# A change to a kernel

A Trainium2 kernel in raw Bass. Each change is traced through the code before it is run; then its result is given, and at the end why.

## The inputs

The reference program's inputs, by name, type and shape:

~~~text
x: float32 [6250, 128]
src: int32 [200000]
dst: int32 [200000]
edge_attr_64: float32 [200000, 64]
L0_gnn_W_e: float32 [64, 128]
L0_gnn_b_e: float32 [128]
L0_gnn_eps: float32 [1]
L0_gnn_W1: float32 [128, 256]
L0_gnn_b1: float32 [256]
L0_gnn_gamma: float32 [256]
L0_gnn_beta: float32 [256]
L0_gnn_W2: float32 [256, 128]
L0_gnn_b2: float32 [128]
L1_gnn_W0: float32 [128, 128]
L1_gnn_b0: float32 [128]
L1_gnn_W1: float32 [128, 128]
L1_gnn_b1: float32 [128]
L1_gnn_W2: float32 [128, 128]
L1_gnn_b2: float32 [128]
~~~

## The kernel

This version passes the check below. Parts that the changes do not touch are left out, as marked.

~~~python
from contextlib import ExitStack
import concourse.bass as bass
from concourse import mybir
F32 = mybir.dt.float32
F32R = mybir.dt.float32r
BF16 = mybir.dt.bfloat16
F16 = mybir.dt.float16
U8 = mybir.dt.uint8
I32 = mybir.dt.int32
ALU = mybir.AluOpType
ACT = mybir.ActivationFunctionType
AX_X = mybir.AxisListType.X
P = 128
J = 8
GE = P * J
W = 72
R = 4
D = 10
XB = 5
RB = 16
RE = 3
RING = 5
SLOTS = 4
TC = J + 2
FLAG_STEP = 20
PC = 7
CB = 50
BY_DVE = 4
WIDE = 2
TOP12 = -4096
MAGIC = 12582912.0
FREE_COL = 500
IN_TABLE = "the tables hold offsets of these banks and blocks, made from node numbers below N"
def cdiv(a, b):
    return -(-a // b)
def build(nc, E, x_flat, x_rows, x_cols, src_slots, src_chunks, dst_rows, dst_slots, dst_chunks, edge_cols, we_rows, par_cols,
          w1_rows, w2_rows, wg_rows, b2_row, out):
    N, F = out.shape
    FE = edge_cols.shape[1]
    H = w1_rows.shape[1]
    NT = cdiv(N, P)
    NP = NT * P
    NL = N - (NT - 1) * P
    KW = cdiv(N, W)
    NA = max(NP, KW * W) + W
    G = cdiv(E, GE)
    GF = E // GE
    REST = E - GF * GE
    TP = REST // J
    G1 = G - P
    CH = G * J
    NCHK = cdiv(E, P)
    HC = NT * D
    NBLK = N // D
    PIECES = NT // PC
    NCB = cdiv(NBLK, CB)
    LASTC = (NBLK - CB * (NCB - 1)) * D
    NB = cdiv(N, 512)
# ... lines 59 to 62 left out
    hws = nc.dram_tensor("hws_scratch", (NP, F), F32)
    x1s = nc.dram_tensor("x1_spill", (NP, F), F32)
    tscr = nc.dram_tensor("table_scratch", (2 * P, 5 * J), I32)
    adj = nc.dram_tensor("adjacency", (P, NBLK + 8, HC), U8)
    with ExitStack() as ctx:
        def sb(name, shape, dt=F32):
            return ctx.enter_context(nc.sbuf_tensor(name, shape, dt))
        def sem(name):
            return ctx.enter_context(nc.semaphore(name))
        def here():
            return cdiv(nc.sbuf_base, 32) * 32
# ... lines 74 to 90 left out
        flag_i = sb("flag_i", [1, 2], I32)
        csum = sb("csum", [P, 2, NCB * PIECES])
        dinv_c = sb("dinv_c", [P, NT])
        stats = sb("stats", [P, NT, 6])
        stat2 = sb("stat2", [P, 2, NB, 6])
        mv = sb("mv", [P, NT, 2])
        rstd = sb("rstd", [P, NT])
        shift = sb("shift", [P, NT])
        bn = sb("bn", [P, 2, 4])
        gmm = sb("gmm", [P, 2, 3])
        blocks = sb("blocks", [P, 2, TC + J])
        cid = sb("cid", [P, 2, TC])
        over = sb("over", [P, 2, TC])
        small = sb("small", [P, 3, 2, J])
        fin = sb("fin", [P, 2, J])
        back = sb("back", [P, 2, J])
        tenth = sb("tenth", [P, 2, 2, J])
        fifth = sb("fifth", [P, 2, J])
        odd = sb("odd", [P, 2, J])
        bank = sb("bank", [P, 4, 2, J])
        wrap = sb("wrap", [P, 4, 2, J])
        basei = sb("basei", [1, G], I32)
        dead_at = here()
        iota_c = sb("iota_c", [P, 2 * HC], F16)
        idx = sb("idx", [P, G, J], I32)
        rel = sb("rel", [P, G, J])
        key = sb("key", [P, CH])
        low2 = sb("low2", [P, CH], F16)
        tab = sb("tab", [3, G * 2 * J], I32)
        work = sb("work", [P, 8160])
        xn_at = here()
        xn = sb("xn", [P, NT, F])
        dead_end = nc.sbuf_base
        acc_at = here()
        acc = sb("acc", [P, 2, NA])
        z_at = here()
        z = sb("z", [P, 2, NP])
        hT = z[:, 0, :]
        dinv_r = acc[:, 1, 0:NP]
        zf = z[:, :, :].rearrange("p a n -> p (a n)")
        gath = work[:, 0:R * J * F].rearrange("p (r j f) -> p r j f", r=R, j=J)
        eaT = work[:, 4096:4096 + RE * J * P].rearrange("p (r j e) -> p r j e", r=RE, j=J)
        onehot = sb("onehot", [P, 2, J, W])
        dst_r = zf[:, 0:2 * TC * P].rearrange("p (t c e) -> p t c e", t=2, c=TC).bitcast(I32)
        dst_c = zf[:, 2560:2560 + CH].bitcast(I32)
        src_c = zf[:, 4128:4128 + CH].bitcast(I32)
        dst_s = zf[:, 5696:5696 + CH].rearrange("p (g j) -> p g j", j=J).bitcast(I32)
        raw_q = zf[:, 7264:7264 + CH]
        raw_hi = zf[:, 8832:8832 + CH].bitcast(I32)
        diag = zf[:, 10400:10400 + 2 * P].rearrange("p (t e) -> p t e", t=2)
        tabi = zf[:, 10656:10656 + 10 * J].rearrange("p (t k) -> p t k", t=2).bitcast(I32)
        hot = zf[:, 0:RB * HC].bitcast(BF16).rearrange("p (r n) -> p r n", r=RB)
        lows = zf[:, RB * HC:RB * HC + 2 * J * P // 2].bitcast(BF16).rearrange("p (s q n) -> p s q n", s=2, q=J)
        full_at = 4096 + RE * J * P
        full = work[:, full_at:full_at + SLOTS * HC // 2].bitcast(U8).rearrange("p (s n) -> p s n", s=SLOTS)
        wide_at = dead_at
        rowt_at = cdiv(wide_at + WIDE * PC * CB * D * 4, 32) * 32
        halves_at = rowt_at + 2 * 2 * 2048
        halves = nc.alloc_sbuf_tensor_at("halves", [P, 2, NT, F], F32R, offset=halves_at)
        rowt = nc.alloc_sbuf_tensor_at("rowt", [P, 2, 512], F32, offset=rowt_at)
        cut = nc.alloc_sbuf_tensor_at("cut", [P, 2, 512], F32, offset=rowt_at + 4096)
        wide = nc.alloc_sbuf_tensor_at("wide", [P, WIDE, PC, CB * D], F32R, offset=wide_at)
        counts = [nc.alloc_sbuf_tensor_at(f"counts{i}", [P, CB, HC], U8, offset=at)
                  for i, at in enumerate((acc_at, z_at + NP * 4))]
        x1b = z[:, 1, :].rearrange("p (t f) -> p t f", t=NT)
        assert halves_at + 2 * NT * F * 4 <= dead_end and CB * HC <= NP * 4
        psE0 = ctx.enter_context(nc.psum_tensor("psE0", [P, J, P], F32))
        psA = ctx.enter_context(nc.psum_tensor("psA", [P, 5, 512], F32))
        psS = ctx.enter_context(nc.psum_tensor("psS", [P, 512], F32))
        psT0 = psA[:, 4, :]
        psE = [psE0, psA[:, 0:2, :].rearrange("p b (a e) -> p (b a) e", e=P)]
        psT = [psT0, psA[:, 2, :]]
        ring = psA[:, :, :].rearrange("p b n -> p (b n)")
        win = psS[:, 0:2 * W].rearrange("p (a w) -> p a w", a=2)
        x_in = sem("x_in")
        idx_in = sem("idx_in")
        cols_in = sem("cols_in")
        dst_in = sem("dst_in")
        slots_in = sem("slots_in")
        chunks_in = sem("chunks_in")
        we_in = sem("we_in")
        cols_par_in = sem("cols_par_in")
        base_ok = sem("base_ok")
        base_mm = sem("base_mm")
        par_in = sem("par_in")
        const_ok = sem("const_ok")
        passed = sem("passed")
        step = sem("step")
        ident_ok = sem("ident_ok")
        eps_ok = sem("eps_ok")
        bad_ok = sem("bad_ok")
        low_ok = sem("low_ok")
        rel_ok = sem("rel_ok")
        col_mm = sem("col_mm")
        agg0_ok = sem("agg0_ok")
        deg0_ok = sem("deg0_ok")
        tab_ok = sem("tab_ok")
        tab_out = sem("tab_out")
        tab_in = sem("tab_in")
        ea_in = [sem(f"ea_in{i}") for i in range(RE)]
        rows_in = [sem(f"rows_in{i}") for i in range(R)]
        edge_mm = sem("edge_mm")
        sum_ok = sem("sum_ok")
        msg_ok = sem("msg_ok")
        hot_ok = sem("hot_ok")
        win_mm = sem("win_mm")
        win_added = sem("win_added")
        chunk_ok = sem("chunk_ok")
        chunk_mm = sem("chunk_mm")
        evac_ok = sem("evac_ok")
        stored = [sem(f"stored{i}") for i in range(SLOTS)]
        mlp_mm = sem("mlp_mm")
        z_ok = sem("z_ok")
        bn_ok = sem("bn_ok")
        y_ok = sem("y_ok")
        o_mm = sem("o_mm")
        o_ok = sem("o_ok")
        x1_ok = sem("x1_ok")
        x1_out = sem("x1_out")
        x1_back = sem("x1_back")
        ln_stat = sem("ln_stat")
        ln_var = sem("ln_var")
        ln_dev = sem("ln_dev")
        ln_inv = sem("ln_inv")
        ln_ok = sem("ln_ok")
        bias_ok = sem("bias_ok")
        dev_c = sem("dev_c")
        dev_r = sem("dev_r")
        inv_r = sem("inv_r")
        var_ok = sem("var_ok")
        dev_ok = sem("dev_ok")
        col_ok = sem("col_ok")
        root_ok = sem("root_ok")
        t_mm = sem("t_mm")
        t_ok = sem("t_ok")
        over_ok = sem("over_ok")
        over_mm = sem("over_mm")
        flag_ok = sem("flag_ok")
        a_in = [sem(f"a_in{k}") for k in range(2)]
        wide_ve = sem("wide_ve")
        wide_act = sem("wide_act")
        wide_used = sem("wide_used")
        wide_used2 = sem("wide_used2")
        d_cut = sem("d_cut")
        d_high = sem("d_high")
        d_hw = sem("d_hw")
        d_taken = sem("d_taken")
        d_split = sem("d_split")
        d_mm = sem("d_mm")
        d_out = sem("d_out")
        d_h = sem("d_h")
        f_mm = sem("f_mm")
        f_ok = sem("f_ok")
        out_in = sem("out_in")
        N_CONST = 8
        N_PAR = 4
        POOLE = [mybir.EngineType.Pool]
        SPE = [mybir.EngineType.SP]
        ACTE = [mybir.EngineType.Activation]
        PEE = [mybir.EngineType.PE]
        DVEE = [mybir.EngineType.DVE]
        STEP_E, STEP_O, STEP_C, STEP_V, STEP_S = range(5)
        def number(engines, ap, low, high):
            return nc.values_load(ap, engines=engines, min_val=low, max_val=high,
                                  skip_runtime_bounds_check_because=IN_TABLE)
        def numbers(engines, ap, low, high):
            return nc.values_load_multi_w_load_instructions(ap, engines=engines, min_val=low, max_val=high,
                                                            skip_runtime_bounds_check_because=IN_TABLE)[1]
        def apart(eng):
            eng.sem_inc(passed, 1)
        def either(eng, engines, k, general_path):
            eng.wait_ge(flag_ok, k + 1)
            general = number(engines, flag_i[0:1, k:k + 1], 0, 1)
            with eng.If(general):
                general_path(eng)
            with eng.Else():
                apart(eng)
        def size(g):
            return P if g < GF else TP
        def unit(lay, b, c):
            return (lay * NCB + b) * PIECES + c
        def alone(q):
            return WIDE <= q % (NCB * PIECES) < PIECES
        def shares_ve(q):
            return sum(not alone(k) for k in range(q + 1))
        def ready_after(c):
            return min((PC * c + PC - 1) // 4 + 1, NB4 - 1)
        def blocks_in(b):
            return min(CB, NBLK - CB * b)
        def widen(q, b, t0, t1):
            nb = blocks_in(b)
            to = wide[:, q % WIDE, t0:t1, 0:nb * D].rearrange("p a (k d) -> p a k d", d=D)
            c = q % PIECES
            fro = counts[b_slot(q)][:, 0:nb, D * (PC * c + t0):D * (PC * c + t1)].rearrange("p k (a d) -> p a k d", d=D)
            return to, fro
        def b_slot(q):
            return (q // PIECES) % 2
        def load_ea(sp, g):
            if g >= RE:
                sp.wait_ge(edge_mm, g - RE + 1)
            sp.dma_start(eaT[0:FE, g % RE, :, :], edge_cols[g, :, :, :]).then_inc(ea_in[g % RE], 16)
# ... lines 292 to 299 left out
        def general_index_loads(sp, sems, with_src):
            sp.dma_start(g_dst, dst_slots[:, :, :]).then_inc(sems["dst"], 16)
            if with_src:
                sp.dma_start(idx[:, :, :], src_slots[:, :, :]).then_inc(sems["idx"], 16)
        def general_groups(eng, body):
            with eng.Fori(0, GF) as g:
                body(g, P)
            body(GF, TP)
        def general_stage(act, sems, at, g, n):
            act.wait_ge(sems["done"], at * KW + g * KW + 1)
            act.activation(g_stage[0:n, :], idx[0:n, bass.ds(g, 1), :].rearrange("p a j -> p (a j)"), ACT.Copy
                           ).then_inc(sems["stage"], 1)
        def general_gather(gp, sems, table, at, g, n):
            gp.wait_ge(sems["stage"], at + g + 1)
            apart(gp)
            for j in range(J):
                gp.indirect_dma_start(g_rows[0:n, j, :], None, table, bass.IndirectOffsetOnAxis(ap=g_stage[0:n, j:j + 1], axis=0)
                                      ).then_inc(sems["rows"], 16)
        def general_window_mm(pe, sems, at, g, n, degrees):
            with pe.Fori(0, KW) as k:
                pe.wait_ge(sems["hot"], at * KW + g * KW + k + 1)
                pe.wait_ge(sems["done"], at * KW + g * KW + k + 1)
                for j in range(J):
                    mm = pe.matmul(psS[:, 0:W], g_rows[0:n, j, :], onehot[0:n, 0, j, :], start=(j == 0), stop=(j == J - 1))
                if degrees:
                    high = onehot[0:n, 0, :, :].bitcast(BF16).rearrange("p j (w h) -> p j w h", h=2)
                    for j in range(J):
                        mm = pe.matmul(psS[:, W:2 * W], ones_b[0:n, :], high[:, j, :, 1], start=(j == 0), stop=(j == J - 1))
                mm.then_inc(sems["mm"], 1)
# ... lines 329 to 343 left out
        def general_sum_sp(sp):
            general_index_loads(sp, sem_s, False)
            sp.wait_ge(win_added, G)
            sp.dma_start(acc[:, 0, 0:NP], x_cols[:, :]).then_inc(sem_s["cols"], 16)
            def body(g, n):
                sp.wait_ge(sem_s["done"], g * KW + 1)
                part = edge_cols[bass.ds(g, 1), :, :, :].rearrange("a k j p -> k (a j p)")
                sp.dma_start(eaT[0:FE, 0, :, :].rearrange("k j p -> k (j p)"), part).then_inc(sem_s["ea"], 16)
            general_groups(sp, body)
        def general_sum_pool(gp):
            general_groups(gp, lambda g, n: general_gather(gp, sem_s, x_flat[:, :], 0, g, n))
        def general_sum_act(act):
            def body(g, n):
                general_stage(act, sem_s, 0, g, n)
                act.wait_ge(sem_s["sum"], g + 1)
                act.activation(g_rows[0:n, :, :], g_rows[0:n, :, :], ACT.Relu).then_inc(sem_s["msg"], 1)
            general_groups(act, body)
        def general_sum_pe(pe):
            def body(g, n):
                pe.wait_ge(sem_s["ea"], 16 * g + 16)
                for j in range(J):
                    mm = pe.matmul(psE0[0:n, j, :], eaT[0:FE + 1, 0, j, 0:n], we[:, :], start=True, stop=True)
                mm.then_inc(sem_s["prod"], 1)
                pe.wait_ge(sem_s["msg"], g + 1)
                apart(pe)
                general_window_mm(pe, sem_s, 0, g, n, True)
            general_groups(pe, body)
            pe.wait_ge(sem_s["done"], G * KW + 1)
# ... lines 372 to 383 left out
            def body(g, n):
                ve.wait_ge(sem_s["rows"], 16 * J * g + 16 * J)
                ve.wait_ge(sem_s["prod"], g + 1)
                ve.tensor_tensor(g_rows[0:n, :, :], psE0[0:n, :, :], g_rows[0:n, :, :], ALU.add).then_inc(sem_s["sum"], 1)
                ve.wait_ge(sem_s["done"], g * KW + 1)
                general_window_add(ve, sem_s, 0, g, n, True)
            general_groups(ve, body)
            ve.wait_ge(sem_s["done"], G * KW + 1)
        def general_layers_sp(sp):
            general_index_loads(sp, sem_g, True)
            for lay in range(3):
                for b in range(NB4):
                    n = min(4, NT - 4 * b)
                    sp.wait_ge(sem_g["row"], lay * NB4 + (b + 1))
                    sp.dma_start(hws[4 * b * P:(4 * b + n) * P, :].rearrange("(t p) f -> p t f", p=P),
                                 xn[:, 4 * b:4 * b + n, :]).then_inc(sem_g["table"], 16)
            sp.wait_ge(sem_g["table"], 48 * NB4)
        def general_layers_pool(gp):
            for lay in range(3):
                gp.wait_ge(sem_g["table"], (lay + 1) * (16 * NB4))
                general_groups(gp, lambda g, n: general_gather(gp, sem_g, hws[:, :], lay * G, g, n))
        def general_layers_act(act):
            act.wait_ge(sem_g["idx"], 16)
            for lay in range(3):
                act.wait_ge(sem_g["acc0"], lay * NB + NB)
                general_groups(act, lambda g, n: general_stage(act, sem_g, lay * G, g, n))
                for b in range(NB):
                    n = min(512, NP - 512 * b)
                    act.wait_ge(sem_g["scaled"], lay * NB + (b + 1))
                    act.activation(hT[:, 512 * b:512 * b + n], acc[:, 0, 512 * b:512 * b + n], ACT.Relu,
                                   bias=bg[:, lay:lay + 1]).then_inc(sem_g["h"], 1)
                act.wait_ge(sem_g["h"], lay * NB + NB)
# ... lines 416 to 443 left out
                def body(g, n):
                    pe.wait_ge(sem_g["rows"], 16 * J * (lay * G) + 16 * J * g + 16 * J)
                    apart(pe)
                    general_window_mm(pe, sem_g, lay * G, g, n, False)
# ... lines 448 to 465 left out
                    if lay > 0 and b == 0:
                        ve.wait_ge(sem_g["table"], lay * 16 * NB4)
                    ve.tensor_tensor(xn[:, 4 * b:4 * b + n, :], psT[b % 2][:, 0:P * n].rearrange("p (a e) -> p a e", a=n),
                                     dinv_c[:, 4 * b:4 * b + n].unsqueeze(2).to_broadcast([P, n, F]), ALU.mult
                                     ).then_inc(sem_g["row"], 1)
                for b in range(NB):
                    n = min(512, NP - 512 * b)
                    ve.wait_ge(sem_g["self"], lay * NB + (b + 1))
                    ve.tensor_tensor(acc[:, 0, 512 * b:512 * b + n], psE[b % 2][:, 0:4, :].rearrange("p a e -> p (a e)")[:, 0:n],
                                     dinv_r[:, 512 * b:512 * b + n], ALU.mult).then_inc(sem_g["acc0"], 1)
                ve.wait_ge(sem_g["acc0"], lay * NB + NB)
                apart(ve)
                general_groups(ve, lambda g, n: general_window_add(ve, sem_g, lay * G, g, n, False))
                ve.wait_ge(sem_g["done"], (lay + 1) * G * KW + 1)
                for b in range(NB):
                    n = min(512, NP - 512 * b)
                    ve.tensor_tensor(acc[:, 0, 512 * b:512 * b + n], acc[:, 0, 512 * b:512 * b + n],
                                     dinv_r[:, 512 * b:512 * b + n], ALU.mult).then_inc(sem_g["scaled"], 1)
                ve.wait_ge(sem_g["h"], lay * NB + NB)
        block = ctx.enter_context(nc.Block())
        @block.sync
        def _(sp):
            sp.dma_start(idx[:, :, :], src_slots[:, :, :]).then_inc(idx_in, 16)
            for g in range(RE):
                load_ea(sp, g)
            sp.wait_ge(tab_ok, 1)
            sp.dma_start(tscr[:, :].rearrange("(t p) k -> p t k", p=P), tabi[:, :, :]).then_inc(tab_out, 16)
            sp.wait_ge(tab_out, 16)
            sp.dma_start(tab[0:2, :].rearrange("r (g i) -> r g i", i=2 * J),
                         tscr[0:G, 0:4 * J].rearrange("g (r i) -> r g i", i=2 * J)).then_inc(tab_in, 16)
            sp.dma_start(tab[2:3, 0:G * J].rearrange("r (g i) -> r g i", i=J),
                         tscr[0:G, 4 * J:5 * J].rearrange("g (r i) -> r g i", r=1)).then_inc(tab_in, 16)
            sp.wait_ge(tab_in, 32)
            def store(p, at):
                sp.wait_ge(evac_ok, 2 * p + 2)
                if p >= 1:
                    sp.wait_ge(stored[(p - 1) % SLOTS], 16 * ((p - 1) // SLOTS + 1))
                sp.dma_start(adj[:, bass.ds(at, 2), :].rearrange("p a n -> p (a n)"), full[:, p % SLOTS, :]
                             ).then_inc(stored[p % SLOTS], 16)
            for s in range(G):
                if s + RE < G:
                    load_ea(sp, s + RE)
                at = numbers(SPE, tab[2:3, J * s:J * s + J], 0, NBLK + 6)
                for i in range(J // 2):
                    store(J // 2 * s + i, at[2 * i])
            either(sp, SPE, 0, general_sum_sp)
            for i in range(SLOTS):
                sp.wait_ge(stored[i], 16 * ((J // 2 * G + SLOTS - 1 - i) // SLOTS))
            for lay in range(3):
                for b in range(NCB):
                    q = unit(lay, b, 0)
                    if lay == 0 and b == 0:
                        sp.wait_ge(mlp_mm, NB)
                    elif lay == 0 and b == 1:
                        for r in range(NB4):
                            n = min(4, NT - 4 * r)
                            sp.wait_ge(x1_ok, r + 1)
                            sp.dma_start(x1s[4 * r * P:(4 * r + n) * P, :].rearrange("(t p) f -> p t f", p=P),
                                         xn[:, 4 * r:4 * r + n, :]).then_inc(x1_out, 16)
                        sp.wait_ge(o_mm, NB4)
                    if q >= 2 * PIECES:
                        sp.wait_ge(wide_ve, shares_ve(q - PIECES - 1))
                        sp.wait_ge(wide_act, q - PIECES)
                    nb = blocks_in(b)
                    sp.dma_start(counts[b_slot(q)][:, 0:nb, :], adj[:, CB * b + 1:CB * b + 1 + nb, :]).then_inc(a_in[b_slot(q)], 16)
            sp.wait_ge(wide_ve, shares_ve(unit(2, NCB - 2, PIECES - 1)))
            sp.wait_ge(wide_act, unit(2, NCB - 1, 0))
            sp.dma_start(x1b[:, :, :], x1s[:, :].rearrange("(t p) f -> p t f", p=P)).then_inc(x1_back, 16)
            either(sp, SPE, 1, general_layers_sp)
            for b in range(NB4):
                n = min(4, NT - 4 * b)
                sp.wait_ge(f_ok, min(4 * (b + 1), NT))
                if b < NB4 - 1:
                    sp.dma_start(out[4 * b * P:4 * (b + 1) * P, :].rearrange("(t p) f -> p t f", p=P),
                                 x1b[:, 4 * b:4 * b + n, :]).then_inc(out_in, 16)
                else:
                    sp.dma_start(out[(NT - 1) * P:N, :], x1b[0:NL, NT - 1, :]).then_inc(out_in, 16)
            sp.wait_ge(out_in, 16 * NB4)
        @block.gpsimd
        def _(gp):
            gp.iota(iota_c[:, :], [[1, 2 * HC]], base=0, channel_multiplier=0,
                    allow_small_or_imprecise_dtypes=True).then_inc(const_ok, 1)
            gp.iota(pid[:, :], [[1, 1]], base=0, channel_multiplier=1,
                    allow_small_or_imprecise_dtypes=True).then_inc(const_ok, 1)
            gp.iota(iota_w[:, :], [[1, W]], base=0, channel_multiplier=0,
                    allow_small_or_imprecise_dtypes=True).then_inc(const_ok, 1)
            gp.iota(cid[:, :, :], [[J * P, 2], [1, TC]], base=-1, channel_multiplier=J,
                    allow_small_or_imprecise_dtypes=True).then_inc(const_ok, 1)
            gp.memset(ones[:, :], 1.0).then_inc(const_ok, 1)
            gp.memset(ones_b[:, :], 1.0).then_inc(const_ok, 1)
            gp.memset(tiny[:, :], 1e-5).then_inc(const_ok, 1)
            gp.memset(csum[:, :, :], 0.0).then_inc(const_ok, 1)
            gp.memset(acc[:, 1, :], 0.0).then_inc(deg0_ok, 1)
            gp.memset(acc[:, 0, NP:NA], 0.0).then_inc(deg0_ok, 1)
            gp.wait_ge(idx_in, 16)
            gp.wait_ge(tab_ok, 1)
            for g in range(G):
                if g >= R:
                    gp.wait_ge(win_mm, g - R + 1)
                for j in range(J):
                    gp.indirect_dma_start(gath[0:size(g), g % R, j, :], None, x_flat[:, :],
                                          bass.IndirectOffsetOnAxis(ap=idx[0:size(g), g, j:j + 1], axis=0)
                                          ).then_inc(rows_in[g % R], 16)
            either(gp, POOLE, 0, general_sum_pool)
            either(gp, POOLE, 1, general_layers_pool)
        @block.scalar
        def _(act):
            act.dma_start(dst_r[:, :, :, :].rearrange("p t c e -> p t (c e)"), dst_rows[:, :, :]).then_inc(dst_in, 16)
            act.dma_start(we[:, :], we_rows[:, :]).then_inc(we_in, 16)
            act.dma_start(par[:, :], par_cols[:, :]).then_inc(cols_par_in, 16)
            act.dma_start(dst_c, dst_chunks[:, :]).then_inc(chunks_in, 16)
            act.dma_start(src_c, src_chunks[:, :]).then_inc(chunks_in, 16)
            act.dma_start(dst_s, dst_slots[:, :, :]).then_inc(slots_in, 16)
            act.dma_start(acc[:, 0, 0:NP], x_cols[:, :]).then_inc(cols_in, 16)
            act.dma_start(w1[:, :], w1_rows[:, :]).then_inc(par_in, 16)
            act.dma_start(w2[:, :, :], w2_rows[:, :, :]).then_inc(par_in, 16)
            act.dma_start(wg[:, :, :], wg_rows[:, :, :]).then_inc(par_in, 16)
            act.dma_start(b2r[:, :], b2_row.partition_broadcast(P)).then_inc(par_in, 16)
            act.dma_start(xn[:, :, :], x_rows[:, :, :]).then_inc(x_in, 16)
            def rectify(g):
                n = size(g)
                act.wait_ge(sum_ok, g + 1)
                act.activation(gath[0:n, g % R, :, :], gath[0:n, g % R, :, :], ACT.Relu).then_inc(msg_ok, 1)
            act.wait_ge(cols_par_in, 16)
            act.activation(one_eps[:, :], par[:, 9:10], ACT.Copy, bias=1.0).then_inc(eps_ok, 1)
            act.wait_ge(eps_ok, 1)
            act.wait_ge(cols_in, 16)
            act.activation(acc[:, 0, 0:NP], acc[:, 0, 0:NP], ACT.Copy, scale=one_eps[:, 0:1]).then_inc(agg0_ok, 1)
            rectify(0)
            def evacuate(p, at0, at1):
                act.wait_ge(chunk_mm, p + 1)
                if p >= SLOTS:
                    act.wait_ge(stored[p % SLOTS], 16 * (p // SLOTS))
                for i, at in enumerate((at0, at1)):
                    act.activation(full[:, p % SLOTS, HC * i:HC * i + HC], ring[:, bass.ds(at, HC)], ACT.Copy).then_inc(evac_ok, 1)
            act.wait_ge(tab_in, 32)
            for s in range(G):
                p = J // 2 * s
                row = 2 * J * s + J
                at = numbers(ACTE, tab[1:2, row:row + J], 0, 4 * 512)
                for i in range(J // 2):
                    if i == J // 4 and s + 1 < G:
                        rectify(s + 1)
                    evacuate(p + i, at[2 * i], at[2 * i + 1])
            either(act, ACTE, 0, general_sum_act)
            for b in range(NB):
                n = min(512, N - 512 * b)
                act.wait_ge(mlp_mm, b + 1)
                for h in range(2):
                    act.activation(z[:, h, 512 * b:512 * b + n], psE[b % 2][:, 4 * h:4 * h + 4, :].rearrange(
                        "p a e -> p (a e)")[:, 0:n], ACT.Identity, bias=cols[:, h:h + 1]).then_inc(z_ok, 1)
            act.wait_ge(bn_ok, 2)
            for h in range(2):
                act.activation(bn[:, h, 2:3], bn[:, h, 1:2], ACT.Sqrt, bias=tiny[:, 0:1]).then_inc(root_ok, 1)
            act.wait_ge(col_mm, 1)
            act.activation(dinv_c[:, :], psS[:, 0:NT], ACT.Sqrt, bias=1.0).then_inc(dev_c, 1)
            def rectified_bn(b):
                n = min(512, N - 512 * b)
                for h in range(2):
                    act.activation(z[:, h, 512 * b:512 * b + n], z[:, h, 512 * b:512 * b + n], ACT.Relu,
                                   bias=bn[:, h, 3:4], scale=bn[:, h, 2:3]).then_inc(y_ok, 1)
            def deviation(b):
                n = min(4, NT - 4 * b)
                act.wait_ge(ln_var, b + 1)
                act.activation(rstd[:, 4 * b:4 * b + n], mv[:, 4 * b:4 * b + n, 1], ACT.Sqrt, bias=tiny[:, 0:1]).then_inc(ln_dev, 1)
            def normalised(b):
                n = min(4, NT - 4 * b)
                act.wait_ge(ln_inv, b + 1)
                for t in range(4 * b, 4 * b + n):
                    ins = act.activation(xn[:, t, :], xn[:, t, :], ACT.Identity, bias=shift[:, t:t + 1], scale=rstd[:, t:t + 1])
                ins.then_inc(x1_ok, 1)
            act.wait_ge(bn_ok, 3)
            for b in range(NB4 + 2):
                if b < NB:
                    rectified_bn(b)
                if 1 <= b <= NB4:
                    deviation(b - 1)
                if b >= 2:
                    normalised(b - 2)
            def root_of_degrees(b):
                n = CB * D if b < NCB - 1 else LASTC
                part = dinv_r[:, CB * D * b:CB * D * b + n]
                act.activation(part, part, ACT.Sqrt, bias=1.0).then_inc(dev_r, 1)
            def widen_act(q, b):
                act.wait_ge(a_in[b_slot(q)], 16 * (q // PIECES // 2 + 1))
                if q >= WIDE:
                    if alone(q):
                        act.wait_ge(wide_used, q - WIDE + 1)
                    act.wait_ge(wide_used2, q - WIDE + 1)
                to, fro = widen(q, b, 0 if alone(q) else BY_DVE, PC)
                if q < NCB * PIECES:
                    act.activation(to, fro, ACT.Copy, accum_out=csum[:, 1, q:q + 1]).then_inc(wide_act, 1)
                else:
                    act.activation(to, fro, ACT.Copy).then_inc(wide_act, 1)
            def high_half(lay, b):
                n = min(4, NT - 4 * b)
                act.wait_ge(d_cut, lay * NB4 + b + 1)
                if b == 0 and lay == 0:
                    act.wait_ge(x1_out, 16 * NB4)
                elif b == 0:
                    act.wait_ge(d_mm, lay * NCB)
                act.activation(halves[:, 0, 4 * b:4 * b + n, :], cut[:, b % 2, 0:P * n].rearrange("p (a e) -> p a e", a=n),
                               ACT.Copy).then_inc(d_high, 1)
            def relu_out(lay, b):
                n = CB * D if b < NCB - 1 else LASTC
                act.wait_ge(d_out, lay * NCB + (b + 1))
                act.activation(hT[:, CB * D * b:CB * D * b + n], rowt[:, b % 2, 0:n], ACT.Relu, bias=bg[:, lay:lay + 1]
                               ).then_inc(d_h, 1)
# ... lines 674 to 701 left out
            def edge_product(g, j0, j1):
                n = size(g)
                if j0 == 0:
                    pe.wait_ge(ea_in[g % RE], 16 * (g // RE + 1))
                    if g >= 1:
                        pe.wait_ge(sum_ok, g)
                for j in range(j0, j1):
                    mm = pe.matmul(psE0[0:n, j, :], eaT[0:FE + 1, g % RE, j, 0:n], we[:, :], start=True, stop=True)
                if j1 == J:
                    mm.then_inc(edge_mm, 1)
# ... lines 712 to 773 left out
            def second_product(b):
                n = min(4, NT - 4 * b)
                pe.wait_ge(y_ok, min(2 * (b + 1), 2 * NB))
                if b >= 2:
                    pe.wait_ge(o_ok, b - 1)
                for t in range(4 * b, 4 * b + n):
                    m = min(P, N - P * t)
                    for h in range(2):
                        mm = pe.matmul(psT[b % 2][0:m, P * (t % 4):P * (t % 4) + P], z[:, h, P * t:P * t + m],
                                       w2[:, h, :], start=(h == 0), stop=(h == 1))
                mm.then_inc(o_mm, 1)
            def turned_rows(b):
                n = min(4, NT - 4 * b)
                pe.wait_ge(x1_ok, b + 1)
                if b >= 2:
                    pe.wait_ge(t_ok, b - 1)
                for t in range(n):
                    mm = pe.transpose(psE[b % 2][:, t, :], xn[:, 4 * b + t, :], ident[:, :])
                mm.then_inc(t_mm, 1)
# ... lines 793 to 799 left out
            def rows_times_weights(lay, b):
                n = min(4, NT - 4 * b)
                if lay > 0:
                    pe.wait_ge(d_h, (lay - 1) * NCB + min((512 * b + P * n - 1) // (CB * D), NCB - 1) + 1)
                if b >= 2:
                    pe.wait_ge(d_taken, lay * NB4 + (b - 1))
                for t in range(n):
                    mm = pe.matmul(psT[b % 2][:, P * t:P * t + P], hT[:, P * (4 * b + t):P * (4 * b + t) + P],
                                   wg[:, lay, :], start=True, stop=True)
                mm.then_inc(d_hw, 1)
# ... lines 810 to 849 left out
            pe.matmul(psS[:, 0:1], ones[:, :], flag[:, 2:3], start=True, stop=True)
            pe.transpose(psT0[0:1, 0:P], flag[:, 0:1], ident[:, :]).then_inc(over_mm, 1)
            pe.wait_ge(d_h, 3 * NCB)
            either(pe, PEE, 1, general_layers_pe)
            for b in range(NB4):
                n = min(4, NT - 4 * b)
                if b >= 2:
                    pe.wait_ge(o_ok, NB4 + b - 1)
                for t in range(n):
                    mm = pe.transpose(psT[b % 2][:, P * t:P * t + P], hT[:, P * (4 * b + t):P * (4 * b + t) + P],
                                      ident[:, :])
                mm.then_inc(f_mm, 1)
        @block.vector
        def _(ve):
            steps = [0]
            def link(ins):
                ins.then_inc(step, 1)
                steps[0] += 1
                ve.wait_ge(step, steps[0])
            ve.wait_ge(const_ok, N_CONST)
            link(ve.tensor_scalar(ident[:, :], iota_c[:, 0:P], pid[:, 0:1], None, ALU.is_equal))
            ve.tensor_copy(ident_r[:, :], ident[:, :]).then_inc(ident_ok, 1)
            link(ve.memset(psA[:, RING - 1, :], 0.0))
            link(ve.memset(eaT[FE:FE + 1, :, :, :], 1.0))
            first, top = blocks[:, :, 0:TC], blocks[:, :, TC:TC + J]
            here_, prev, nxt = first[:, :, 1:J + 1], first[:, :, 0:J], first[:, :, 2:J + 2]
            ve.wait_ge(dst_in, 16)
            link(ve.tensor_reduce(first, dst_r, AX_X, ALU.min))
            link(ve.tensor_reduce(top, dst_r[:, :, 1:J + 1, :], AX_X, ALU.max))
            link(ve.tensor_reduce(gmm[:, :, 0], here_, AX_X, ALU.min))
            link(ve.tensor_reduce(gmm[:, :, 1], top, AX_X, ALU.max))
            for t in range(2):
                ve.tensor_scalar(diag[:, t, :], ident[:, :], gmm[:, t, 0:1], None, ALU.mult).then_inc(base_ok, 1)
            link(ve.tensor_scalar(blocks[:, :, :], blocks[:, :, :], 0.1, -0.45, ALU.mult, ALU.add))
            link(ve.tensor_scalar(blocks[:, :, :], blocks[:, :, :], MAGIC, None, ALU.add))
            link(ve.tensor_scalar(blocks[:, :, :], blocks[:, :, :], -MAGIC, None, ALU.add))
            link(ve.tensor_scalar(over[:, :, :], cid[:, :, :], float(1 - NCHK), 0.0, ALU.add, ALU.max))
            link(ve.tensor_tensor(first, first, over[:, :, :], ALU.add))
            ahead, t1, t2 = (small[:, i, :, :] for i in range(3))
            link(ve.tensor_tensor(ahead, nxt, here_, ALU.subtract))
            link(ve.tensor_scalar(fin[:, :, :], ahead, 1.0, None, ALU.is_equal))
            link(ve.tensor_tensor(back[:, :, :], prev, here_, ALU.subtract))
            link(ve.tensor_scalar(back[:, :, :], back[:, :, :], -1.0, 0.0, ALU.max, ALU.min))
            link(ve.tensor_scalar(tenth[:, 0, :, :], here_, 0.2, -0.4, ALU.mult, ALU.add))
            link(ve.tensor_scalar(tenth[:, 1, :, :], here_, 0.5, -0.25, ALU.mult, ALU.add))
            link(ve.tensor_scalar(tenth[:, :, :, :], tenth[:, :, :, :], MAGIC, None, ALU.add))
            link(ve.tensor_scalar(tenth[:, :, :, :], tenth[:, :, :, :], -MAGIC, None, ALU.add))
            link(ve.scalar_tensor_tensor(fifth[:, :, :], tenth[:, 0, :, :], -float(RING), here_, ALU.mult, ALU.add))
            link(ve.scalar_tensor_tensor(odd[:, :, :], tenth[:, 1, :, :], 2.0, here_, ALU.mult, ALU.subtract))
            link(ve.tensor_tensor(bank[:, STEP_E, :, :], fifth[:, :, :], odd[:, :, :], ALU.subtract))
            link(ve.scalar_tensor_tensor(bank[:, STEP_O, :, :], odd[:, :, :], 1.0, fifth[:, :, :], ALU.add, ALU.add))
            link(ve.scalar_tensor_tensor(bank[:, STEP_C, :, :], back[:, :, :], 2.0, fifth[:, :, :], ALU.add, ALU.add))
            link(ve.scalar_tensor_tensor(bank[:, STEP_V, :, :], fin[:, :, :], RING - 1.0, fifth[:, :, :], ALU.add, ALU.add))
            link(ve.tensor_scalar(wrap[:, :, :, :], bank[:, :, :, :], float(RING), -float(RING), ALU.is_ge, ALU.mult))
            link(ve.tensor_tensor(bank[:, :, :, :], bank[:, :, :, :], wrap[:, :, :, :], ALU.add))
            link(ve.tensor_scalar(bank[:, :, :, :], bank[:, :, :, :], 512.0, None, ALU.mult))
            link(ve.tensor_scalar(bank[:, STEP_C, :, :], bank[:, STEP_C, :, :], float(FREE_COL), None, ALU.add))
            link(ve.tensor_copy(tabi[:, :, 0:4 * J].rearrange("p t (k j) -> p k t j", j=J), bank[:, :, :, :]))
            ve.tensor_tensor(tabi[:, :, 4 * J:5 * J], here_, fin[:, :, :], ALU.add).then_inc(tab_ok, 1)
            ve.wait_ge(chunks_in, 32)
            link(ve.tensor_scalar(raw_q, dst_c, 0.05, -0.475, ALU.mult, ALU.add))
            link(ve.tensor_scalar(raw_q, raw_q, MAGIC, None, ALU.add))
            link(ve.tensor_scalar(raw_q, raw_q, -MAGIC, None, ALU.add))
            link(ve.scalar_tensor_tensor(key[:, :], raw_q, -2.0 * D, dst_c, ALU.mult, ALU.add))
            link(ve.tensor_scalar(raw_q, key[:, :], float(D), float(HC - D), ALU.is_ge, ALU.mult))
            link(ve.tensor_tensor(key[:, :], key[:, :], raw_q, ALU.add))
            link(ve.tensor_scalar(raw_hi, src_c, 7, 0xFFFF, ALU.logical_shift_right, ALU.bitwise_and))
            link(ve.scalar_tensor_tensor(key[:, :], raw_hi, float(D), key[:, :], ALU.mult, ALU.add))
            link(ve.memset(key[P // 2:P, NCHK - 1:NCHK], -1.0))
            link(ve.memset(key[:, NCHK:CH], -1.0))
            link(ve.tensor_scalar(raw_hi, src_c, 0, P - 1, ALU.logical_shift_right, ALU.bitwise_and))
            link(ve.tensor_copy(low2[:, :], raw_hi))
            ve.wait_ge(slots_in, 16)
            ve.wait_ge(base_mm, 1)
            ve.tensor_copy(basei[:, :], psS[0:1, 0:G]).then_inc(rel_ok, 1)
            ve.tensor_tensor(rel[:, :, :], dst_s, psS[:, 0:G].unsqueeze(2).to_broadcast([P, G, J]), ALU.subtract
                             ).then_inc(rel_ok, 1)
            ve.wait_ge(rel_ok, 2)
            def find_bad():
                link(ve.tensor_tensor(t1, ahead, fin[:, :, :], ALU.not_equal))
                link(ve.tensor_tensor(t2, top, here_, ALU.subtract))
                link(ve.scalar_tensor_tensor(t1, t2, 1.0, t1, ALU.is_gt, ALU.add))
                own = cid[:, :, 1:J + 1]
                link(ve.tensor_scalar(t2, own, float(NCHK - 1), None, ALU.is_equal))
                link(ve.scalar_tensor_tensor(t2, here_, float(NBLK - 2), t2, ALU.is_lt, ALU.mult))
                link(ve.tensor_tensor(t1, t1, t2, ALU.add))
                link(ve.tensor_scalar(t2, own, 0.0, None, ALU.is_equal))
                link(ve.scalar_tensor_tensor(t2, here_, 0.0, t2, ALU.is_gt, ALU.mult))
                link(ve.tensor_tensor(t1, t1, t2, ALU.add))
                link(ve.tensor_reduce(flag[:, 0:1], t1.rearrange("p t j -> p (t j)"), AX_X, ALU.max))
                link(ve.tensor_tensor(gmm[:, :, 2], gmm[:, :, 1], gmm[:, :, 0], ALU.subtract))
                link(ve.tensor_scalar(gmm[:, :, 2], gmm[:, :, 2], float(W), None, ALU.is_ge))
                ve.tensor_reduce(flag[:, 1:2], gmm[:, :, 2], AX_X, ALU.max).then_inc(bad_ok, 1)
            def raise_flag():
                ve.wait_ge(over_mm, 1)
                ve.wait_ge(win_mm, FLAG_STEP + 1)
                link(ve.tensor_reduce(flag[0:1, 3:4], psS[0:1, 2 * P:3 * P], AX_X, ALU.max))
                link(ve.tensor_scalar(flag_i[0:1, 0:1], flag[0:1, 3:4], 0.0, None, ALU.is_gt))
            def add_rows(g):
                n = size(g)
                ve.wait_ge(rows_in[g % R], 16 * J * (g // R + 1))
                ve.wait_ge(edge_mm, g + 1)
                ve.tensor_tensor(gath[0:n, g % R, :, :], psE0[0:n, :, :], gath[0:n, g % R, :, :], ALU.add).then_inc(sum_ok, 1)
            def window_hot(g):
                n = size(g)
                if g >= 2:
                    ve.wait_ge(win_mm, g - 1)
                ve.tensor_tensor(onehot[0:n, g % 2, :, :], rel[0:n, g, :].unsqueeze(2).to_broadcast([n, J, W]),
                                 iota_w[0:n, :].unsqueeze(1).to_broadcast([n, J, W]), ALU.is_equal).then_inc(hot_ok, 1)
            def low_hots(s):
                if s >= 2:
                    ve.wait_ge(chunk_mm, J // 2 * (s - 1))
                ve.tensor_tensor(lows[:, s % 2, :, :], low2[:, J * s:J * s + J].unsqueeze(2).to_broadcast([P, J, P]),
                                 iota_c[:, 0:P].unsqueeze(1).to_broadcast([P, J, P]), ALU.is_equal).then_inc(low_ok, 1)
            def chunk_hot(k):
                if k >= RB:
                    ve.wait_ge(chunk_mm, (k - RB) // 2 + 1)
                if k % J == 0:
                    ve.wait_ge(low_ok, k // J + 1)
                ve.tensor_scalar(hot[:, k % RB, :], iota_c[:, :], key[:, k:k + 1], None, ALU.is_equal).then_inc(chunk_ok, 1)
            def add_window(g, at):
                ve.wait_ge(win_mm, g + 1)
                ve.tensor_tensor(acc[:, :, bass.ds(at, W)], win, acc[:, :, bass.ds(at, W)], ALU.add).then_inc(win_added, 1)
            def base_of(g):
                return number(DVEE, basei[0:1, g:g + 1], 0, N - 1)
            add_rows(0)
            window_hot(0)
            low_hots(0)
            for i in range(J):
                chunk_hot(i)
            ve.wait_ge(agg0_ok, 1)
            ve.wait_ge(deg0_ok, 2)
            for s in range(G):
                at = base_of(s)
                if s + 1 < G:
                    add_rows(s + 1)
                    window_hot(s + 1)
                    low_hots(s + 1)
                    for i in range(4):
                        chunk_hot(J * (s + 1) + i)
                if s >= 1:
                    ve.wait_ge(win_added, s)
                if s == FLAG_STEP:
                    raise_flag()
                add_window(s, at)
                if s == 6:
                    find_bad()
                if s == 8:
                    ve.wait_ge(x_in, 16)
                    ve.wait_ge(par_in, 16 * N_PAR)
                    for t0, t1, m in ((0, NT - 1, P), (NT - 1, NT, NL)):
                        ins = ve.tensor_tensor(xn[0:m, t0:t1, :], xn[0:m, t0:t1, :],
                                               b2r[0:m, :].unsqueeze(1).to_broadcast([m, t1 - t0, F]), ALU.add)
                    ins.then_inc(bias_ok, 1)
                if s + 1 < G:
                    for i in range(4, J):
                        chunk_hot(J * (s + 1) + i)
            ve.wait_ge(win_added, G)
            ve.engine_nop().then_inc(flag_ok, 1)
            either(ve, DVEE, 0, general_sum_ve)
            for b in range(NB):
                n = min(512, N - 512 * b)
                ve.wait_ge(z_ok, 2 * (b + 1))
                for h in range(2):
                    ve.bn_stats(stat2[:, h, b, :], z[:, h, 512 * b:512 * b + n]).then_inc(step, 1)
                    steps[0] += 1
            ve.wait_ge(step, steps[0])
            for h in range(2):
                ve.bn_aggr(bn[:, h, 0:2], stat2[:, h, :, :].rearrange("p b s -> p (b s)")).then_inc(bn_ok, 1)
            ve.wait_ge(root_ok, 2)
            for h in range(2):
                link(ve.reciprocal(bn[:, h, 2:3], bn[:, h, 2:3]))
                link(ve.tensor_tensor(bn[:, h, 2:3], bn[:, h, 2:3], cols[:, 2 + h:3 + h], ALU.mult))
                link(ve.tensor_tensor(bn[:, h, 3:4], bn[:, h, 0:1], bn[:, h, 2:3], ALU.mult))
                link(ve.tensor_tensor(bn[:, h, 3:4], cols[:, 4 + h:5 + h], bn[:, h, 3:4], ALU.subtract))
            ve.engine_nop().then_inc(bn_ok, 1)
            ve.wait_ge(dev_c, 1)
            ve.reciprocal(dinv_c[:, :], dinv_c[:, :]).then_inc(col_ok, 1)
            def normalise(turn_, rows_, done):
                for t in range(NT):
                    ve.bn_stats(stats[:, t, :], rows_[:, t, :]).then_inc(step, 1)
                for t in range(NT):
                    ve.wait_ge(step, steps[0] + NT)
                    ve.bn_aggr(mv[:, t, :], stats[:, t, :]).then_inc(step, 1)
                steps[0] += 2 * NT
                ve.wait_ge(step, steps[0])
                ve.engine_nop().then_inc(var_ok, 1)
                ve.wait_ge(dev_ok, turn_ + 1)
                link(ve.reciprocal(rstd[:, :], rstd[:, :]))
                for t in range(NT):
                    ve.tensor_scalar(rows_[:, t, :], rows_[:, t, :], mv[:, t, 0:1], rstd[:, t:t + 1], ALU.subtract,
                                     ALU.mult).then_inc(done, 1)
            def residual_and_moments(b):
                n = min(4, NT - 4 * b)
                m = P if b < NB4 - 1 else NL
                part = xn[0:m, 4 * b:4 * b + n, :]
                ve.wait_ge(o_mm, b + 1)
                ve.tensor_tensor(part, psT[b % 2][0:m, 0:P * n].rearrange("p (a e) -> p a e", a=n), part, ALU.add
                                 ).then_inc(o_ok, 1)
                ve.wait_ge(o_ok, b + 1)
                for t in range(4 * b, 4 * b + n):
# ... lines 1051 to 1055 left out
            def inverse(b):
                n = min(4, NT - 4 * b)
                ve.wait_ge(ln_dev, b + 1)
                ve.reciprocal(rstd[:, 4 * b:4 * b + n], rstd[:, 4 * b:4 * b + n]).then_inc(ln_ok, 1)
                ve.wait_ge(ln_ok, b + 1)
                ve.scalar_tensor_tensor(shift[:, 4 * b:4 * b + n], mv[:, 4 * b:4 * b + n, 0], -1.0, rstd[:, 4 * b:4 * b + n],
                                        ALU.mult, ALU.mult).then_inc(ln_inv, 1)
            def take_turned(b):
                n = min(4, NT - 4 * b)
                ve.wait_ge(t_mm, b + 1)
                ve.tensor_copy(hT[:, 512 * b:512 * b + P * n], psE[b % 2][:, 0:n, :].rearrange("p a e -> p (a e)")
                               ).then_inc(t_ok, 1)
# ... lines 1068 to 1076 left out
            def inverse_root(b):
                n = CB * D if b < NCB - 1 else LASTC
                part = dinv_r[:, CB * D * b:CB * D * b + n]
                ve.wait_ge(dev_r, b + 1)
                ve.reciprocal(part, part).then_inc(inv_r, 1)
            def widen_ve(q, b):
                ve.wait_ge(a_in[b_slot(q)], 16 * (q // PIECES // 2 + 1))
                if q >= WIDE:
                    ve.wait_ge(wide_used, q - WIDE + 1)
                to, fro = widen(q, b, 0, BY_DVE)
                if q < NCB * PIECES:
                    ve.tensor_scalar(to, fro, 1.0, None, ALU.mult, ALU.add, accum_out=csum[:, 0, q:q + 1]).then_inc(wide_ve, 1)
                else:
                    ve.tensor_copy(to, fro).then_inc(wide_ve, 1)
# ... lines 1091 to 1112 left out
            def scale_out(lay, b):
                n = CB * D if b < NCB - 1 else LASTC
                if lay == 0:
                    ve.wait_ge(inv_r, b + 1)
                ve.wait_ge(d_mm, lay * NCB + (b + 1))
                if b >= 2:
                    ve.wait_ge(d_h, lay * NCB + (b - 1))
                ve.tensor_tensor(rowt[:, b % 2, 0:n], psE[b % 2][:, 0:4, :].rearrange("p a e -> p (a e)")[:, 0:n],
                                 dinv_r[:, CB * D * b:CB * D * b + n], ALU.mult).then_inc(d_out, 1)
# ... lines 1122 to 1160 left out
def kernel(**inputs):
# ... lines 1162 to 1171 left out
    src, dst = (np.concatenate([a, np.tile(a[-64:], cdiv(more, 64))[:more]]) for a in (src, dst))
    attr = np.concatenate([attr, np.zeros((more, attr.shape[1]), attr.dtype)])
    x = np.concatenate([x, np.zeros((tiles * P - n, f), x.dtype)])
    ends = np.concatenate([np.tile(dst[:1], P), dst, np.tile(dst[-64:], ((2 * P - groups) * GE + P) // 64)])
# ... lines 1176 to 1178 left out
    laid = dict(x_flat=x, x_rows=x.reshape(tiles, P, f).transpose(1, 0, 2), x_cols=x.T,
# ... lines 1180 to 1184 left out
                par_cols=np.concatenate([weight[k].reshape(-1, P).T for k in ("L0_gnn_b1", "L0_gnn_gamma", "L0_gnn_beta",
                                                                              "L1_gnn_b0", "L1_gnn_b1", "L1_gnn_b2")]
                                        + [np.tile(weight["L0_gnn_eps"], (P, 1))], axis=1),
# ... lines 1188 to 1190 left out
    for name, value in laid.items():
        arrays[f"in_{name}"] = np.ascontiguousarray(value)
        args[name] = nc.dram_tensor(f"in_{name}", arrays[f"in_{name}"].shape,
                                    mybir.dt.from_np(arrays[f"in_{name}"].dtype), kind="ExternalInput").ap()
    out = nc.dram_tensor("out_0", (n, f), F32, kind="ExternalOutput").ap()
# ... lines 1196 to 1199 left out
~~~

## The check

Each version is built for the chip and then run in the instruction-level simulator with its race detector on. The run must end, and the outputs must be finite and agree with the reference within bounds. A version can fail by a data race, a semaphore race, a deadlock, NaN or inf, wrong values, a read of memory that it has not written, or a refusal by the build. The simulator fills memory that was never written with NaN and refuses most reads of bytes that still belong to an earlier tile. The race detector takes semaphore waits and drains, with what follows from them, as order. Queue order serves between TensorE's matmuls and transposes, except in the row-tile case below; on another engine it does not order a compute instruction's write after an earlier compute instruction's read, whatever the distance. It also counts as data races, when nothing orders them, two engines on one PSUM bank and 32-partition quadrant, reads included; two matmuls from different row tiles of one tiling mode into one bank and quadrant; and two Pool instructions in which different Q7 cores both read or both write the same 16 partitions, the cores being counted from each operand's start partition. A wait on an engine's compute instruction covers its earlier compute instructions. Most reads of SBUF or PSUM bytes last written under another tensor's name are refused, padding included.

## Change 1, to the kernel above

~~~diff
--- before.py
+++ after.py
@@ -188,7 +188,7 @@
         tab_out = sem("tab_out")
         tab_in = sem("tab_in")
         ea_in = [sem(f"ea_in{i}") for i in range(RE)]
-        rows_in = [sem(f"rows_in{i}") for i in range(R)]
+        rows_in = [[sem(f"rows_in{i}_{h}") for h in range(2)] for i in range(R)]
         edge_mm = sem("edge_mm")
         sum_ok = sem("sum_ok")
         msg_ok = sem("msg_ok")
@@ -563,9 +563,12 @@
                 if g >= R:
                     gp.wait_ge(win_mm, g - R + 1)
                 for j in range(J):
+                    k = J * g + j - 2
+                    if k >= 0:
+                        gp.wait_ge(rows_in[k // J % R][k % 2], 16 * (J // 2 * (k // J // R) + k % J // 2 + 1))
                     gp.indirect_dma_start(gath[0:size(g), g % R, j, :], None, x_flat[:, :],
                                           bass.IndirectOffsetOnAxis(ap=idx[0:size(g), g, j:j + 1], axis=0)
-                                          ).then_inc(rows_in[g % R], 16)
+                                          ).then_inc(rows_in[g % R][j % 2], 16)
             either(gp, POOLE, 0, general_sum_pool)
             either(gp, POOLE, 1, general_layers_pool)
         @block.scalar
@@ -947,7 +950,8 @@
                 link(ve.tensor_scalar(flag_i[0:1, 0:1], flag[0:1, 3:4], 0.0, None, ALU.is_gt))
             def add_rows(g):
                 n = size(g)
-                ve.wait_ge(rows_in[g % R], 16 * J * (g // R + 1))
+                for h in range(2):
+                    ve.wait_ge(rows_in[g % R][h], 16 * (J // 2) * (g // R + 1))
                 ve.wait_ge(edge_mm, g + 1)
                 ve.tensor_tensor(gath[0:n, g % R, :, :], psE0[0:n, :, :], gath[0:n, g % R, :, :], ALU.add).then_inc(sum_ok, 1)
             def window_hot(g):
~~~

### Trace

1. Hunks.
 - Semaphores: `rows_in` changes from R=4 semaphores to a 4x2 nest, `rows_in{i}_{h}`; four more are taken.
 - Pool loop: a wait on the gather two positions back comes before each `indirect_dma_start`, and the increment moves to `rows_in[g % R][j % 2]`. The `gath` slots and `idx` columns are unchanged.
 - `add_rows`: one wait for 16*J*(g//R+1) becomes two waits for 16*(J//2)*(g//R+1), one per half.

2. Allocation. The names `rows_in0_0` to `rows_in3_1` are distinct, and `sem` is the existing helper. Does the count fit? The printed list holds roughly a hundred semaphores, plus those of the `sem_s` and `sem_g` dictionaries, whose creation is left out. The Trainium skill gives 256 per core, and four more are small against the room left by the printed list. The printed uses of `rows_in` are the increment and `add_rows`, both changed; the general paths use `sems["rows"]`. The omitted part of `window` cannot be checked here.

3. Sizes. `dst_c` begins at 2560 and `src_c` at 2560+CH=4128, if the views are packed; then CH=1568 and G=196. The last group has g=195 in slot 3, with `size(195)` equal to P or TP. Does a short gather still give 16? The skill's DMA page says that all 16 engines post on the software path whatever the shape, so every gather adds 16.

4. First trips of the Pool loop. For g=0, j=0 and 1, k is -2 and -1, so no wait. At j=2, k=0: `rows_in[0][0]` >= 16*(0+0+1)=16, met by gather 0. At j=3, k=1: `rows_in[0][1]` >= 16, met by gather 1. At j=4, k=2: (2%8)//2=1, so [0][0] >= 32, met by gathers 0 and 2. At j=7, k=5: [0][1] >= 48, met by gathers 1, 3 and 5. `k % J // 2` parses from the left, as needed.

5. Group boundary. At g=1, j=0, k=6: [0][0] >= 16*(3+1)=64, which is gathers 0, 2, 4, 6 of group 0. At j=1, k=7: [0][1] >= 64, gathers 1, 3, 5, 7. At j=2, k=8: k//J=1, so [1][0] >= 16. Since J is even, k%2 equals the parity of the earlier j, so the half that is waited on is the half that was incremented.

6. Middle and last trips. At g=4, j=2, k=32: slot 0, 32//8//4=1, target 16*(4+0+1)=80; group 0 left 64 and gather (4,0) brings 80. At g=195, j=7, k=1565: 1565//8=195, slot 3, half 1, 195//4=48, (1565%8)//2=2, target 16*(192+3)=3120. Half 1 holds 48*64=3072 from groups 3 to 191, and j=1, 3, 5 add 48, making 3120. All reachable.

7. Can a different increment meet a wait? Gather n waits for gather n-2 in full before it is issued, and n-2 has the same parity. Where both fall in one group, they share a semaphore, so only one DMA is ever in flight per semaphore. Across a reuse of slot 0, group 4 begins only after gathers (3,6) and (3,7) are reached through the same chain, hence after group 0's. The skill's warning about two in-flight DMAs on one semaphore is therefore satisfied more tightly than before.

8. `add_rows(g)`. Each half gets J//2=4 gathers per group, so group 0 needs 64 on each, group 4 needs 128, group 195 needs 64*49=3136. The last two gathers, which no later Pool wait on `rows_in` counts, are included: 3120+16=3136 on half 1, and likewise on half 0. Could an increment of group g+4 fill the count early? It is issued after gathers of group g have full counts, and after `gp.wait_ge(win_mm, g - R + 1)`. Both halves being awaited, all eight columns j have landed before the addition reads `gath`.

9. Deadlock? The new Pool waits depend only on DMAs already issued on that queue, not on another engine. Their completion needs no later Pool instruction. The `win_mm` wait of group g still precedes only that group's gathers: group 4 needs `win_mm` 1, which needs group 0's rows. Those were issued and complete without group 4. No cycle is formed.

10. Overwrite of `gath` slots: the write at g=4 still follows `win_mm` >= 1, placed before the j loop. `idx` is still covered by `idx_in`. The neighbouring Pool instructions are waits and gathers, so no new operand needs a legality check.

11. Weighing. The change bounds gathers in flight to two and loses no order. The riskiest access is the `gath` read in `add_rows` now that the completion is split over two semaphores; `for h in range(2):` with target 16*(J//2)*(g//R+1) closes it, including the final pair. The forecast is a pass, probably slower.

Verdict before the run: it passes the check (chance of passing: 94 in 100).

### Result

The version passed the check. It also gave the right result on a Trainium2 chip.

## Why change 1 passed

A near version failed with a semaphore race:

~~~text
SemaphoreRace: Pool (I-8023) waits for semaphore $128 rows_in0 >= 16, which can be met by Pool (I-8017) (incremented it to 16) and also by Pool (I-8020) (incremented it to 32): on hardware the wait may pass after either.
~~~

From that version to this one:

~~~diff
--- before.py
+++ after.py
@@ -189,5 +189,5 @@
         tab_in = sem("tab_in")
         ea_in = [sem(f"ea_in{i}") for i in range(RE)]
-        rows_in = [sem(f"rows_in{i}") for i in range(R)]
+        rows_in = [[sem(f"rows_in{i}_{h}") for h in range(2)] for i in range(R)]
         edge_mm = sem("edge_mm")
         sum_ok = sem("sum_ok")
@@ -564,10 +564,10 @@
                     gp.wait_ge(win_mm, g - R + 1)
                 for j in range(J):
-                    if J * g + j >= 2:
-                        k = J * g + j - 2
-                        gp.wait_ge(rows_in[k // J % R], 16 * (J * (k // J // R) + k % J + 1))
+                    k = J * g + j - 2
+                    if k >= 0:
+                        gp.wait_ge(rows_in[k // J % R][k % 2], 16 * (J // 2 * (k // J // R) + k % J // 2 + 1))
                     gp.indirect_dma_start(gath[0:size(g), g % R, j, :], None, x_flat[:, :],
                                           bass.IndirectOffsetOnAxis(ap=idx[0:size(g), g, j:j + 1], axis=0)
-                                          ).then_inc(rows_in[g % R], 16)
+                                          ).then_inc(rows_in[g % R][j % 2], 16)
             either(gp, POOLE, 0, general_sum_pool)
             either(gp, POOLE, 1, general_layers_pool)
@@ -951,5 +951,6 @@
             def add_rows(g):
                 n = size(g)
-                ve.wait_ge(rows_in[g % R], 16 * J * (g // R + 1))
+                for h in range(2):
+                    ve.wait_ge(rows_in[g % R][h], 16 * (J // 2) * (g // R + 1))
                 ve.wait_ge(edge_mm, g + 1)
                 ve.tensor_tensor(gath[0:n, g % R, :, :], psE0[0:n, :, :], gath[0:n, g % R, :, :], ALU.add).then_inc(sum_ok, 1)
~~~

The place where this could most easily break is a Pool wait for a partial count. At g=0, j=2 the wait is for 16 on a gather semaphore while gathers 0 and 1 may both be in flight.

In the near version both increment `rows_in[0]`, so either can supply the 16. The message says this: `rows_in0 >= 16` "can be met by Pool (I-8017)" and also by I-8020. These are likely gathers 0 and 1, with I-8023 gather 2.

The line that cures it is `.then_inc(rows_in[g % R][j % 2], 16)`, together with the wait on `rows_in[k // J % R][k % 2]`. Gather n waits for gather n-2 in full, which has the same parity, and since J is even, `j % 2` is that parity in every group. Each semaphore therefore has at most one gather in flight, and its count names one gather. The rule comes from the message; the DMA skill page states the chip hazard of two in-flight DMAs sharing a semaphore.

`add_rows` waits for both halves at 16*(J//2)*(g//R+1), 64 each for group 0, so all eight gathers have landed before `gath` is read. The original kernel waited only for the whole group's 128, with reuse of the slot held back by `gp.wait_ge(win_mm, g - R + 1)`.

The trace in hindsight. The forecast was right. Step 7 decided it: one gather in flight per semaphore; step 8 closed the vector engine's read. Step 7 is loose about the slot's reuse: gather (4,0) waits for (3,6) alone, and it is (4,1) that waits for (3,7). Recounted: k=32 gives 80; k=1565 gives 48*64+48=3120; the last target is 64*49=3136. Step 3 derived G=196 on the guess that the views are packed. Step 2 rested on semaphore creation that is left out, and the clean build settles that the count fits. The run also settles the doubt about omitted uses of `rows_in`. The remark in step 11 that the version is probably slower has no timing printed.

To carry over. When waits for partial counts are added on a semaphore that several DMAs increment, check that each increment a wait does not count is ordered after that wait or after the increments that it counts; two semaphores by parity serve a depth of two, provided the consumer waits for both.
